# A change to a kernel

A Trainium2 kernel in raw Bass. Each change is traced through the code before it is run; then its result is given, and at the end why.

## The inputs

From the reference program:

~~~python
kernel_name = 'mk_decoder_postln_d1_seqx_r4_97d4a1'
~~~

The reference program's inputs, by name, type and shape:

~~~text
x: float32 [32, 128, 1024]
ctx_4096: float32 [32, 128, 1024]
L0_attn_wq: float32 [1024, 1024]
L0_attn_wk: float32 [256, 1024]
L0_attn_wv: float32 [256, 1024]
L0_attn_wo: float32 [1024, 1024]
L0_xattn_weight: float32 [128, 128, 3]
L0_ffn_A: float32 [8, 16, 1024]
L0_ffn_B: float32 [8, 1024, 16]
L0_ffn_Wr: float32 [8, 1024]
L0_ffn_br: float32 [8]
~~~

## The kernel

This version passes the check below. Parts that the changes do not touch are left out, as marked.

~~~python
from contextlib import ExitStack
import numpy as np
import concourse.bass as bass
from concourse import mybir
F32 = mybir.dt.float32
F32R = mybir.dt.float32r
ALU = mybir.AluOpType
ACT = mybir.ActivationFunctionType
AX = mybir.AxisListType
B, S, D = 32, 128, 1024
P = 128
KT = D // P
HEADS, KVH, DH = 32, 8, 32
NU = 2
NI = KVH // NU
NJ = HEADS // KVH
NC = NU * NJ
HALF = DH // 2
BANK = 512
KV = KVH * DH
NG = 3
SLOTS = NG * KT
R, H = 16, 8
HR = H * R
LOWW = HR + H
FFN_SCALE = float(H) * 2.0
LN_EPS = 1e-5
COS_EPS = 1e-8
MASKED = 1e30
TAPS = 3
CB = D // P
SIM_PAD = 16
SIM_TABLE = (0, 0, 1, 2, 2)
SB = 32
QB = S // SB
RUNS = [(-(-S * m // TAPS), S * (m + 1) // TAPS) for m in range(TAPS)]
EDGES = [RUNS[m][1] for m in range(TAPS - 1)]
assert [SIM_TABLE[2 * e + k] for e in range(2) for k in range(TAPS)] == \
    [(TAPS * c + k) // S for c in EDGES for k in range(TAPS)]
def after(t, per, k):
    return t * per + k
def arrivals(t, par):
    return (t - par) * (16 // 2) + 16
def wait(eng, sem, count):
    if isinstance(count, int) and count <= 0:
        return
    eng.wait_ge(sem, count)
def valid(t):
    return not isinstance(t, int) or 0 <= t < B
def at_step(t, n):
    return isinstance(t, int) and t == n
def steps(eng, step, first, last, lead, tail):
    lo, hi = first + lead, last - tail + 1
    assert lo % 2 == 0 and hi % 2 == 0
    for t in range(first, lo):
        step(t, t % 2)
    with eng.Fori(lo // 2, hi // 2) as i:
        step(i * 2, 0)
        step(i * 2 + 1, 1)
    for t in range(hi, last + 1):
        step(t, t % 2)
def later_weights(weights):
    lo = weights[:, NG * KT * BANK:2 * NG * KT * BANK]
    both = weights[:].rearrange("p (l m) -> p l m", l=2)
    rest = KT * D + D
    return (both[:, :, 0:KT * D].rearrange("p l (t n) -> p l t n", t=KT),
            both[:, :, KT * D:rest],
            lo[:, rest:rest + 2 * TAPS * P].rearrange("p (l n) -> p l n", l=2))
def build(nc, xT, x, ctx_in, wqkv, wo, wx, wa, wb, br, rope, mask, ident, out):
    ot_dram = nc.dram_tensor("ot_scratch", [B, P, D], F32, kind="Internal").ap()
    cs_dram = nc.dram_tensor("cs_scratch", [B, 2, D], F32, kind="Internal").ap()
    sim_dram = nc.dram_tensor("sim_scratch", [B, len(SIM_TABLE), D + SIM_PAD], F32, kind="Internal").ap()
    with ExitStack() as both:
        weights = both.enter_context(nc.sbuf_tensor("weights", [P, 2 * NG * KT * BANK], F32R))
        raw = both.enter_context(nc.sbuf_tensor("raw", [P, 2, D], F32))
        halves = both.enter_context(nc.sbuf_tensor("halves", [P, 2, 2, KT, S], F32R))
        wo_ps = [both.enter_context(nc.psum_tensor(f"wo_ps{n}", [P, BANK], F32)) for n in range(2)]
        xn0 = both.enter_context(nc.sbuf_tensor("xn0", [P, D], F32))
        kept = both.enter_context(nc.sbuf_tensor("kept", [P, D // 4 + BANK], F32))
        handoff = (
            xn0, [both.enter_context(nc.semaphore(f"xn_in{n}")) for n in range(2)],
            [both.enter_context(nc.semaphore(f"o_in{n}")) for n in range(2)],
            both.enter_context(nc.semaphore("o_hi")),
            both.enter_context(nc.semaphore("o_lo")),
            both.enter_context(nc.semaphore("wo_done")),
            [both.enter_context(nc.semaphore(f"ot_out{n}")) for n in range(NU)],
            both.enter_context(nc.semaphore("ot_read")),
            both.enter_context(nc.semaphore("sim_made")),
            both.enter_context(nc.semaphore("sim_out")),
            both.enter_context(nc.semaphore("added0")),
            both.enter_context(nc.semaphore("counted0")),
            both.enter_context(nc.sbuf_tensor("y0", [P, D], F32)),
            both.enter_context(nc.sbuf_tensor("stats0", [P, 2, 6], F32)),
            both.enter_context(nc.sbuf_tensor("xn1", [P, D], F32)),
            (kept[:, 0:D // 4], kept[:, D // 4:]))
        with ExitStack() as ctx:
            part1(nc, ctx, weights, raw, halves, wo_ps, handoff, xT, ctx_in, wqkv, wo, wx, wb,
                  rope, mask, ident, x, ot_dram, cs_dram, sim_dram)
        with ExitStack() as ctx:
            part2(nc, ctx, weights, raw, halves, wo_ps, handoff, x, wa, br, ident, ot_dram, sim_dram, out)
def part1(nc, ctx, weights, raw, halves, wo_ps, handoff, xT, ctx_in, wqkv, wo, wx, wb,
          rope, mask, ident, x, ot_dram, cs_dram, sim_dram):
    def sb(name, shape, dt=F32):
        return ctx.enter_context(nc.sbuf_tensor(name, shape, dt))
    def ps(name):
        return ctx.enter_context(nc.psum_tensor(name, [P, BANK], F32))
    def sem(name):
        return ctx.enter_context(nc.semaphore(name))
    w_sb = weights[:].rearrange("p (l g t n) -> p l g t n", l=2, g=NG, t=KT)
    xraw = raw[:].rearrange("p a (t s) -> p a t s", t=KT)
    xs = halves
    (xn0, xn_in, o_in, o_hi, o_lo, wo_done, ot_out, ot_read, sim_made, sim_out,
     added0, counted0, y0, stats0, xn1, kept) = handoff
    rope_t = sb("rope_t", [P, 2, 2, 1, DH])
    mask_t = sb("mask_t", [P, S])
    id_t = sb("id_t", [P, P])
    zero = sb("zero", [P, 1])
    rot1 = sb("rot1", [P, 2, BANK])
    rot2 = y0[:].rearrange("p (r n) -> p r n", r=2)
    qn = (xn0[:, BANK:D], xn0[:, 0:BANK])
    kx = [rot1[:, r, KV:BANK] for r in range(2)]
    v_new = sb("v_new", [P, 2, KV])
    v_t = sb("v_t", [P, 2, KV])
    qt = sb("qt", [P, NU, BANK])
    kt = sb("kt", [P, 2, KV])
    sm = sb("sm", [P, 2, BANK])
    smin = sb("smin", [P, 2, NI])
    pexp = sb("pexp", [P, 2, BANK])
    psum_row = sb("psum_row", [P, 2, NI])
    prec = sb("prec", [P, 2, NI])
    pn = sb("pn", [P, 2, BANK])
    blocks = sb("blocks", [P, NU, QB, NJ, NI, SB])
    pt = sb("pt", [P, NU, QB, NJ, NI, SB])
    ot = sb("ot", [P, NU, BANK])
    ctx_t = sb("ctx_t", [P, (CB + 1) * S])
    sq = xn1
    nb = sb("nb", [P, D])
    csum = sb("csum", [P, 2, CB])
    qkv_ps = wo_ps
    s_ps = [ps(f"s_ps{i}") for i in range(NI)]
    turn_ps = ps("turn_ps")
    pv_ps = ps("pv_ps")
    consts_in = sem("consts_in")
    w_in = [sem(f"w_in{n}") for n in range(8)]
    w_hi = sem("w_hi")
    w_lo = sem("w_lo")
    set_up = sem("set_up")
    x_in = [sem("x_in0"), sem("x_in1")]
    c_in = sem("c_in")
    x_hi = sem("x_hi")
    x_lo = sem("x_lo")
    qkv_done = sem("qkv_done")
    rope_read = sem("rope_read")
    roped = sem("roped")
    k_turned = sem("k_turned")
    kt_in = sem("kt_in")
    q_turned = sem("q_turned")
    qt_in = sem("qt_in")
    scored = sem("scored")
    masked = sem("masked")
    expd = sem("expd")
    inverted = sem("inverted")
    scaled = sem("scaled")
    v_in = sem("v_in")
    turned = sem("turned")
    p_in = [sem(f"p_in{u}") for u in range(NU)]
    pv_done = sem("pv_done")
    sq_done = sem("sq_done")
    nb_done = sem("nb_done")
    summed = sem("summed")
    cs_out = sem("cs_out")
    held = sem("held")
    later_in = [sem(f"later_in{n}") for n in range(3)]
    later_hi = sem("later_hi")
    later_lo = [sem("later_lo_dve"), sem("later_lo_pool")]
    cs_in = sem("cs_in")
    cs_edge = sem("cs_edge")
    root = sem("root")
    cos_step = sem("cos_step")
    LAST = B + 1
    LEAD, TAIL = 4, 4
    PERIOD = SLOTS // NC
    AHEAD = 4
    BEHIND = 2
    MOVES = 16 * QB * (QB + 1) // 2
    STAGES = 8
    WARM = 3
    WK = 2
    GP = KT // WK
    PIECES = NG * GP
    HD = D // 2
    block = ctx.enter_context(nc.Block())
    def stage(n):
        u, i = divmod(n % 4, NI // WK)
        home = (blocks, pt)[n % STAGES // 4]
        return home[:, u, i * 2:(i + 1) * 2].rearrange("p k j i q -> p k (j i q)")
    def w_piece(n, part):
        return w_sb[:, part, n // GP, (n % GP) * WK:(n % GP + 1) * WK, :]
    wo_sb, wb_sb, wx_sb = later_weights(weights)
    LATER = KT + 2
    BY_POOL = (1, 3, 5, 8, 9)
    landing = [raw[:, 1], ctx_t[:, 0:D], raw[:, 0]]
    def lands(n):
        return n % 3 if n < KT + 1 else 1
    def later_parts(n):
        src = landing[lands(n)]
        if n < KT:
            return [(src, wo_sb[:, 0, n], wo_sb[:, 1, n])]
        if n == KT + 1:
            return [(src, wb_sb[:, 0], wb_sb[:, 1])]
        return [(src[:, 0:TAPS * P], wx_sb[:, 0], wx_sb[:, 1])]
    def later_done(eng, n):
        by = n in BY_POOL
        wait(eng, later_lo[by], sum((m in BY_POOL) == by for m in range(n + 1)))
    QD = D // 4
    sqs, nbs, norm = nb[:, 0:QD + 1], nb[:, QD + 1:2 * QD + 1], nb[:, 2 * QD + 1:3 * QD + 2]
    own = rot1[:, 0, 0:QD]
    own_out = sem("own_out")
    right, ot_last = kept
    @block.sync
    def _(sp):
        def load_x(t, par):
            wait(sp, x_lo, after(t - 2, 2, 2))
            sp.dma_start(xraw[:, par], xT[t]).then_inc(x_in[par], 16)
        def load_ctx(t):
            wait(sp, sq_done, after(t - 1, 1, 1))
            wait(sp, nb_done, after(t - 1, 2, 2))
            first = ctx_in[t, 0, 0:1]
            sp.dma_start(ctx_t[:], bass.AP(tensor=first.tensor, offset=first.offset,
                                           ap=[[CB * S, P], [1, (CB + 1) * S]])).then_inc(c_in, 16)
        def move_v(t, par):
            wait(sp, pv_done, after(t - 2, NU, NU))
            wait(sp, rope_read, after(t, NG, 1))
            sp.dma_start(v_t[:, par], v_new[:, par]).then_inc(v_in, 16)
        def move_p(a, u):
            if at_step(a, 0):
                sp.wait_ge(set_up, 3)
            wait(sp, turned, after(a, NC, NJ * (u + 1)))
            if u == 1:
                wait(sp, pv_done, after(a - 1, NU, NU))
            for qb in range(QB):
                if at_step(a, B - 1) and u == 1 and qb == QB - 1:
                    continue
                for kb in range(qb + 1):
                    sp.dma_start(pt[kb * SB:(kb + 1) * SB, u, qb], blocks[qb * SB:(qb + 1) * SB, u, kb]
                                 ).then_inc(p_in[u], 16)
        def store_first_half(b):
            wait(sp, ot_read, after(b, NU, 1))
            sp.dma_start(ot_dram[b, :, 0:BANK], ot[:, 0]).then_inc(ot_out[0], 16)
        def store_later_half(b):
            wait(sp, ot_read, after(b, NU, 2))
            sp.dma_start(ot_dram[b, :, BANK:D], ot[:, 1]).then_inc(ot_out[1], 16)
        def load_later(n):
# ... lines 254 to 258 left out
            elif n == 2:
                wait(sp, o_lo, 2)
            else:
                later_done(sp, max(m for m in range(n) if lands(m) == lands(n)))
            dst, arrived = landing[lands(n)], later_in[lands(n)]
            if n < KT:
                sp.dma_start(dst, wo[:, n, :]).then_inc(arrived, 16)
            elif n == KT + 1:
                sp.dma_start(dst, wb).then_inc(arrived, 16)
            else:
                sp.dma_start(dst[:, 0:TAPS * P], wx).then_inc(arrived, 16)
        def load_o(t):
            wait(sp, x_lo, 2 * (B - 1 + t))
            if t == 1:
                later_done(sp, KT - 2)
            for u in range(NU):
                wait(sp, ot_out[u], after(t, 16, 16))
            sp.dma_start(raw[:, t], ot_dram[t]).then_inc(o_in[t], 16)
        def load_third_o():
            later_done(sp, KT)
            for u in range(NU):
                wait(sp, ot_out[u], after(2, 16, 16))
            sp.dma_start(raw[:, 0], ot_dram[2]).then_inc(o_in[0], 16)
        def load_sums():
            sums = cs_dram[0, 0, 0:1]
            sp.wait_ge(cs_out, 16 * B)
            sp.wait_ge(summed, B)
            for dst, at, width in ((sqs, 0, QD + 1), (nbs, D, QD)):
                sp.dma_start(dst, bass.AP(tensor=sums.tensor, offset=sums.offset + at,
                                          ap=[[2 * D, B], [QD, 4], [1, width]])).then_inc(cs_in, 16)
        def store_zeros():
            sp.wait_ge(set_up, 1)
            for row in range(2):
                sp.dma_start(sim_dram[:, row, 0:1], zero[0:B, :],
                             allow_slow_non_contiguous=True).then_inc(sim_out, 16)
        def store_sims():
            sp.wait_ge(sim_made, 1)
            sp.dma_start(sim_row(sim_dram, 2, 0), own).then_inc(own_out, 16)
            sp.wait_ge(sim_made, 2)
            for n, shift in ((0, 1), (1, 1), (3, 0), (4, 0)):
                sp.dma_start(sim_row(sim_dram, n, shift), right).then_inc(sim_out, 16)
        sp.dma_start(xraw[:, 0], xT[0]).then_inc(x_in[0], 16)
        for n in range(PIECES):
            wait(sp, w_lo, n - STAGES + 1)
            sp.dma_start(stage(n), wqkv[n // GP, :, (n % GP) * WK:(n % GP + 1) * WK, :]).then_inc(w_in[n % STAGES], 16)
            if n == GP + 1:
                sp.dma_start(rope_t[:], rope).then_inc(consts_in, 16)
                sp.dma_start(mask_t[:], mask).then_inc(consts_in, 16)
                sp.dma_start(id_t[:], ident).then_inc(consts_in, 16)
        load_x(1, 1)
        load_ctx(0)
        load_x(2, 0)
        store_zeros()
        def step(t, par):
            a, b, c = t - 1, t - 2, t - 3
            if valid(t + 1):
                if not at_step(t, 0) and not at_step(t, 1) and not at_step(t, 2):
                    load_x(t + 1, 1 - par)
                load_ctx(t + 1)
            if at_step(t, B - 2):
                load_o(0)
            if at_step(t, B - 1):
                load_later(1)
            if at_step(t, B):
                load_sums()
                load_later(5)
                load_later(6)
            if valid(a):
                move_v(a, 1 - par)
            if valid(b):
                move_p(b, 1)
            if valid(c) and not at_step(t, LAST):
                store_later_half(c)
            if at_step(t, LAST):
                store_first_half(b)
                store_sims()
            if at_step(t, B):
                load_later(7)
                load_later(8)
                load_o(1)
                wait(sp, q_turned, NU * B)
                sp.dma_start(xn0[:], x[0]).then_inc(xn_in[0], 16)
                sp.wait_ge(sq_done, B)
                sp.dma_start(xn1[:], x[1]).then_inc(xn_in[1], 16)
            if valid(a):
                wait(sp, pv_done, after(a - 1, NU, 1))
            if at_step(t, 1):
                load_x(3, 1)
            if valid(t):
                wait(sp, sq_done, after(t, 1, 1))
                wait(sp, summed, after(t, 1, 1))
                sums = cs_dram[t, 0, 0:1]
                sp.dma_start(bass.AP(tensor=sums.tensor, offset=sums.offset, ap=[[CB, P], [D, 2], [1, CB]]),
                             csum[:]).then_inc(cs_out, 16)
            if at_step(t, B - 1):
                load_later(2)
                load_later(3)
            if valid(a):
                move_p(a, 0)
            if at_step(t, B):
                load_later(9)
                load_third_o()
            if at_step(t, B - 2):
                load_later(0)
            if valid(b) and not at_step(t, LAST):
                store_first_half(b)
            if at_step(t, B):
                store_later_half(b)
            if at_step(t, B - 1):
                load_later(4)
        steps(sp, step, 0, LAST, LEAD, TAIL)
        sp.wait_ge(ot_out[0], 16 * B)
        sp.wait_ge(ot_out[1], 16 * (B - 1))
        sp.wait_ge(own_out, 16)
    @block.tensor
    def _(pe):
        def project(t, par, g, k):
            if g == 0 and k == 0:
                wait(pe, x_lo, after(t, 2, 2))
            if k == 0:
                wait(pe, rope_read, after(t, NG, g - 1))
            if isinstance(t, int) and t == 0 and k % WK == 0:
                pe.wait_ge(w_lo, g * GP + k // WK + 1)
            for n, (xl, wl) in enumerate(((0, 0), (0, 1), (1, 0))):
                mm = pe.matmul(qkv_ps[(par + g) % 2][:], xs[:, par, xl, k], w_sb[:, wl, g, k],
                               start=(k == 0 and n == 0), stop=(k == KT - 1 and n == 2))
            if k == KT - 1:
                mm.then_inc(qkv_done, 1)
        def turn_k(t, par):
            wait(pe, roped, after(t, NG, 1))
            wait(pe, qt_in, after(t - 1, NU, NU))
            for u in range(NU):
                mm = pe.transpose(turn_ps[:, u * P:(u + 1) * P], kx[par][:, u * P:(u + 1) * P], id_t[:])
            mm.then_inc(k_turned, 1)
        def turn_q(t, u):
            wait(pe, roped, after(t, NG, 2 + u))
            if u == 1:
                wait(pe, qt_in, after(t, NU, 1))
            else:
                wait(pe, kt_in, after(t, 1, 1))
            for j in range(NJ):
                mm = pe.transpose(turn_ps[:, j * P:(j + 1) * P], qn[u][:, j * P:(j + 1) * P], id_t[:])
            mm.then_inc(q_turned, 1)
        def score(a, par, u):
            wait(pe, qt_in, after(a, NU, u + 1))
            wait(pe, kt_in, after(a, 1, 1))
            wait(pe, masked, after(a, NC, NJ * u))
            for j in range(NJ):
                for i in range(NI):
                    rows = slice(i * DH, (i + 1) * DH)
                    mm = pe.matmul(s_ps[i][:, j * P:(j + 1) * P], qt[rows, u, j * P:(j + 1) * P],
                                   kt[rows, par, u * P:(u + 1) * P], start=True, stop=True,
                                   tile_position=(i * DH, 0))
            mm.then_inc(scored, 1)
        def weigh(a, par, u):
            wait(pe, p_in[u], after(a, MOVES, MOVES))
            if u == 0:
                wait(pe, v_in, after(a, 16, 16))
            wait(pe, ot_read, after(a, NU, u))
            for i in range(NI):
                g = NI * u + i
                mm = pe.matmul(pv_ps[32 * i:32 * i + 32, :].rearrange("d (j b q) -> d j b q", j=NJ, b=QB),
                               v_t[:, par, g * DH:(g + 1) * DH],
                               pt[:, u, :, :, i].rearrange("p b j q -> p j b q"), start=True, stop=True,
                               tile_position=(0, 32 * i))
            mm.then_inc(pv_done, 1)
        def project_out(t, n, k):
            if n == 0 and k == 0:
                wait(pe, o_lo, 2 * (t + 1))
            if t == 0 and n == 0:
                later_done(pe, k)
            if t == 0 and k == 0:
                wait(pe, rope_read, after(B - 1, NG, n + 2))
            if t == 1 and k == 0:
                wait(pe, added0, n + 1)
            for m, (ol, wl) in enumerate(((0, 0), (0, 1), (1, 0))):
                mm = pe.matmul(wo_ps[n][:], halves[:, t, ol, k], wo_sb[:, wl, k, n * BANK:(n + 1) * BANK],
                               start=(k == 0 and m == 0), stop=(k == KT - 1 and m == 2))
            if k == KT - 1:
                mm.then_inc(wo_done, 1)
        def step(t, par):
            a, b, c = t - 1, t - 2, t - 3
            if at_step(t, 0):
                pe.wait_ge(set_up, 2)
                for _ in range(WARM):
                    pe.matmul(s_ps[0][:], sm[:, 0, 0:P], sm[:, 0], start=True, stop=True)
                for s in range(SLOTS):
                    if s == 2 * KT:
                        pe.wait_ge(consts_in, 48)
                        turn_k(0, 0)
                    project(0, 0, s // KT, s % KT)
                turn_q(0, 0)
                for k in range(AHEAD):
                    project(1, 1, 0, k)
                return
            for s in range(SLOTS):
                if valid(a):
                    if s % (NJ * PERIOD) == 1:
                        score(a, 1 - par, s // (NJ * PERIOD))
                    if s == 9:
                        turn_q(a, 1)
                if s == 1 and valid(c) and not at_step(t, LAST):
                    weigh(c, 1 - par, 1)
                if s == 1 + NJ * PERIOD and valid(b):
                    weigh(b, par, 0)
                if s == 17 and at_step(t, LAST):
                    for k in range(KT):
                        project_out(1, 0, k)
                if s == 17 and (at_step(t, B) or at_step(t, LAST)):
                    weigh(b, par, 1)
                if valid(t):
                    if s == 17:
                        turn_k(t, par)
                    if s == 22:
                        turn_q(t, 0)
                    if not (at_step(t, 1) and s < AHEAD):
                        project(t, par, s // KT, s % KT)
                if at_step(t, B) and s % PERIOD > 0:
                    project_out(0, s % PERIOD - 1, s // PERIOD)
        steps(pe, step, 0, LAST, LEAD, TAIL)
    @block.vector
    def _(dve):
        def rotate(t, par, g):
            r = (par + g) % 2
            src, width = qkv_ps[r], KV if g == 0 else BANK
            tab = rope_t[:, 1 if g == 0 else 0]
            heads = width // DH
            wait(dve, qkv_done, after(t, NG, g + 1))
            wait(dve, roped, after(t, NG, g - 1))
            q3 = src[:, 0:width].rearrange("p (h d) -> p h d", d=DH)
            o1 = rot1[:, r, 0:width].rearrange("p (h d) -> p h d", d=DH)
            o2 = rot2[:, r, 0:width].rearrange("p (h d) -> p h d", d=DH)
            cos = tab[:, 0, 0].unsqueeze(1).broadcast_to([P, heads, DH])
            dve.tensor_tensor(o1, q3, cos, ALU.mult)
            sin = tab[:, 1, 0].rearrange("p (z d) -> p z d", z=2).unsqueeze(1).broadcast_to([P, heads, 2, HALF])
            first = src[:, HALF:HALF + 1]
            swapped = bass.AP(tensor=first.tensor, offset=first.offset,
                              ap=[list(first.ap[0]), [DH, heads], [-HALF, 2], [1, HALF]])
            ins = dve.tensor_tensor(o2.rearrange("p h (z d) -> p h z d", z=2), swapped, sin, ALU.mult)
            if g == 0:
                wait(dve, v_in, after(t - 1, 16, 0))
                ins = dve.tensor_copy(v_new[:, par], src[:, KV:2 * KV])
            ins.then_inc(rope_read, 1)
        def mask_min(a, c):
            u, j = divmod(c, NJ)
            wait(dve, scored, after(a, NU, u + 1))
            wait(dve, expd, after(a, NC, c - 1))
            dve.sem_inc(held)
            for i in range(NI):
                ins = dve.tensor_tensor_reduce(sm[:, c % 2, i * P:(i + 1) * P], s_ps[i][:, j * P:(j + 1) * P],
                                               mask_t[:], 1.0, 3e38, ALU.add, ALU.min, smin[:, c % 2, i:i + 1])
            ins.then_inc(masked, 1)
        def invert(a, c):
            wait(dve, expd, after(a, NC, c + 1))
            wait(dve, scaled, after(a, NC, c - 1))
            dve.reciprocal(prec[:, c % 2], psum_row[:, c % 2]).then_inc(inverted, 1)
        def turn_p(a, c):
            u, j = divmod(c, NJ)
            wait(dve, scaled, after(a, NC, c + 1))
            if j == 0:
                wait(dve, p_in[u], after(a, MOVES, 0))
            dve.transpose(blocks[:, u, :, j], pn[:, c % 2].rearrange("p (i b k) -> p b i k", i=NI, b=QB)
                          ).then_inc(turned, 1)
        def low_later(n):
            dve.wait_ge(later_hi, n + 1)
            for src, hi, lo in later_parts(n):
                ins = dve.tensor_tensor(lo, src, hi.bitcast(F32), ALU.subtract)
            ins.then_inc(later_lo[0], 1)
        def sum_neighbours(t):
            wait(dve, nb_done, after(t, 2, 2))
            wait(dve, cs_out, after(t, 16, 0))
            dve.tensor_reduce(csum[:, 1], nb[:].rearrange("p (j s) -> p j s", s=S), AX.X, ALU.add).then_inc(summed, 1)
        def neighbours_of_second():
            dve.wait_ge(c_in, 16 * 2)
            dve.wait_ge(summed, 1)
            dve.tensor_tensor(nb[:], ctx_t[:, 0:D], ctx_t[:, S:S + D], ALU.mult).then_inc(nb_done, 2)
        def add_first(half):
            cols = slice(half * BANK, (half + 1) * BANK)
            dve.wait_ge(wo_done, half + 1)
            dve.wait_ge(xn_in[0], 16)
            dve.wait_ge(roped, NG * B)
            dve.tensor_tensor(y0[:, cols], wo_ps[half][:], xn0[:, cols], ALU.add).then_inc(added0, 1)
            dve.wait_ge(added0, half + 1)
            dve.bn_stats(stats0[:, half], y0[:, cols]).then_inc(counted0, 1)
        def invert_norms():
            dve.wait_ge(root, 1)
            dve.tensor_scalar(norm, norm, COS_EPS, None, ALU.max).then_inc(cos_step, 1)
            dve.wait_ge(cos_step, 1)
            dve.reciprocal(norm, norm).then_inc(cos_step, 1)
        def cosine(m):
            value, total = ((own, sqs[:, 0:QD]), (right, nbs))[m]
            dve.wait_ge(cos_step, 2 + m)
            dve.tensor_tensor(value, norm[:, 0:QD], norm[:, m:QD + m], ALU.mult).then_inc(cos_step, 1)
            dve.wait_ge(cos_step, 3 + m)
            dve.tensor_tensor(value, value, total, ALU.mult).then_inc(sim_made, 1)
        for n in range(PIECES):
            dve.wait_ge(w_hi, n + 1)
            dve.tensor_tensor(w_piece(n, 1), stage(n), w_piece(n, 0).bitcast(F32), ALU.subtract).then_inc(w_lo, 1)
            if n == 2 * GP - 1:
                dve.wait_ge(consts_in, 48)
                rotate(0, 0, 0)
            if n == PIECES - 2:
                rotate(0, 0, 1)
        def step(t, par):
            a, b = t - 1, t - 2
            if at_step(t, 0):
                dve.wait_ge(x_hi, 2)
                dve.tensor_tensor(xs[:, 1, 1], xraw[:, 1], xs[:, 1, 0].bitcast(F32), ALU.subtract).then_inc(x_lo, 2)
                return
            for p in range(NC):
                if p == 0 and valid(a):
                    rotate(a, 1 - par, 2)
                if p == 0 and valid(b):
                    invert(b, NC - 1)
                if p == 5 and valid(t):
                    rotate(t, par, 1)
                if at_step(t, 1) and p == 4:
                    neighbours_of_second()
                if valid(a):
                    mask_min(a, p)
                if p > 0 and valid(a):
                    invert(a, p - 1)
                if at_step(t, 1) and p == 1:
                    sum_neighbours(0)
                if p == 3 and valid(t) and not at_step(t, 1) or at_step(t, 1) and p == 6:
                    sum_neighbours(t)
                if p < BEHIND and valid(b):
                    turn_p(b, NC - BEHIND + p)
                if p >= BEHIND and valid(a):
                    turn_p(a, p - BEHIND)
                if p == 2 and valid(t):
# ... lines 590 to 607 left out
    def _(act):
        def high_x(t, par):
            wait(act, x_in[par], arrivals(t, par))
            wait(act, qkv_done, after(t - 2, NG, NG))
            nc.scalar.copy(xs[:, par, 0], xraw[:, par]).then_inc(x_hi, 1)
        def square(t):
            wait(act, c_in, after(t, 16, 16))
            wait(act, cs_out, after(t, 16, 0))
            for j in range(CB):
                cols = slice(j * S, (j + 1) * S)
                ins = nc.scalar.activation(sq[:, cols], ctx_t[:, cols], ACT.Square, accum_out=csum[:, 0, j:j + 1])
            ins.then_inc(sq_done, 1)
        def copy_q(t, u):
            wait(act, q_turned, after(t, NU, u + 1))
            wait(act, scored, after(t - 1, NU, u + 1))
            nc.scalar.copy(qt[:, u], turn_ps[:]).then_inc(qt_in, 1)
        def copy_k(t, par):
            wait(act, k_turned, after(t, 1, 1))
            wait(act, scored, after(t - 2, NU, NU))
            nc.scalar.copy(kt[:, par], turn_ps[:, 0:KV]).then_inc(kt_in, 1)
        def exponent(a, c):
            wait(act, masked, after(a, NC, c + 1))
            wait(act, scaled, after(a, NC, c - 1))
            wait(act, inverted, after(a, NC, c - 1))
            for i in range(NI):
                ins = nc.scalar.activation(pexp[:, c % 2, i * P:(i + 1) * P], sm[:, c % 2, i * P:(i + 1) * P],
                                           ACT.Exp, bias=smin[:, c % 2, i:i + 1], scale=-1.0,
                                           accum_out=psum_row[:, c % 2, i:i + 1])
            ins.then_inc(expd, 1)
        def read_ot(a, u):
            wait(act, pv_done, after(a, NU, u + 1))
            if not (at_step(a, B - 1) and u == 1):
                wait(act, ot_out[u], after(a, 16, 0))
            nc.scalar.copy(ot_last if at_step(a, B - 1) and u == 1 else ot[:, u], pv_ps[:]).then_inc(ot_read, 1)
        def move_last_row():
            qb = QB - 1
            act.wait_ge(turned, NC * B)
            act.wait_ge(pv_done, NU * (B - 1))
            for kb in range(QB):
                act.dma_start(pt[kb * SB:(kb + 1) * SB, 1, qb], blocks[qb * SB:(qb + 1) * SB, 1, kb]
                              ).then_inc(p_in[1], 16)
        def high_later(n):
            act.wait_ge(qkv_done, after(B - 1, NG, min(n // (KT // 2), 2) + 1))
            parts = later_parts(n)
            arrived = [m for m in range(n + 1) if lands(m) == lands(n)]
            act.wait_ge(later_in[lands(n)], 16 * sum(len(later_parts(m)) for m in arrived))
            for src, hi, _ in parts:
                ins = nc.scalar.copy(hi, src)
            ins.then_inc(later_hi, 1)
# ... lines 657 to 660 left out
        def load_fourth_o():
            act.wait_ge(o_lo, 4)
            for u in range(NU):
                act.wait_ge(ot_out[u], 16 * 4)
            act.dma_start(raw[:, 1], ot_dram[3]).then_inc(o_in[1], 16)
        def take_root():
            act.wait_ge(cs_in, 16 * 2)
            act.wait_ge(cs_edge, 1)
            nc.scalar.activation(norm, sqs, ACT.Sqrt).then_inc(root, 1)
        def high_out(t):
            act.wait_ge(o_in[t], 16)
            act.wait_ge(qkv_done, after(B - 2 + t, NG, NG))
            nc.scalar.copy(halves[:, t, 0].rearrange("p t s -> p (t s)"), raw[:, t]).then_inc(o_hi, 1)
        def step(t, par):
            a, b, c = t - 1, t - 2, t - 3
            if at_step(t, 0):
# ... lines 677 to 680 left out
                return
            if valid(t) and not at_step(t, 1):
                square(t)
            for p in range(NC):
# ... lines 685 to 688 left out
                if p == 2 and valid(t + 1):
                    high_x(t + 1, 1 - par)
                if p == 3 and valid(c) and not at_step(t, LAST):
                    read_ot(c, 1)
                if p == 5 and valid(b) and not at_step(t, LAST):
                    read_ot(b, 0)
                if p == 7 and at_step(t, LAST):
# ... lines 696 to 726 left out
    def _(pool):
        def low_x(t, par, half):
            k = slice(half * KT // 2, (half + 1) * KT // 2)
            wait(pool, x_hi, after(t, 1, 1))
            pool.tensor_tensor(xs[:, par, 1, k], xraw[:, par, k], xs[:, par, 0, k].bitcast(F32),
                               ALU.subtract).then_inc(x_lo, 1)
        def neighbour(t, half):
            lo, hi = half * HD, (half + 1) * HD
            wait(pool, c_in, after(t, 16, 16))
            wait(pool, summed, after(t - 1, 1, 1))
            pool.tensor_tensor(nb[:, lo:hi], ctx_t[:, lo:hi], ctx_t[:, lo + S:hi + S], ALU.mult).then_inc(nb_done, 1)
        def add_k(t, par):
            r = par % 2
            wait(pool, rope_read, after(t, NG, 1))
            wait(pool, k_turned, after(t - 1, 1, 1))
            pool.tensor_tensor(kx[par], rot1[:, r, 0:KV], rot2[:, r, 0:KV], ALU.add).then_inc(roped, 1)
        def add_q(t, par, u):
            r = (par + 1 + u) % 2
            wait(pool, rope_read, after(t, NG, 2 + u))
            wait(pool, q_turned, after(t - 1, NU, u + 1))
            pool.tensor_tensor(qn[u][:], rot1[:, r], rot2[:, r], ALU.add).then_inc(roped, 1)
        def scale(a, c):
            wait(pool, inverted, after(a, NC, c + 1))
            wait(pool, turned, after(a, NC, c - 1))
            pool.tensor_tensor(pn[:, c % 2].rearrange("p (i s) -> p i s", i=NI),
                               pexp[:, c % 2].rearrange("p (i s) -> p i s", i=NI),
                               prec[:, c % 2].unsqueeze(2).broadcast_to([P, NI, S]), ALU.mult).then_inc(scaled, 1)
# ... lines 754 to 759 left out
        def low_later(n):
            pool.wait_ge(later_hi, n + 1)
            for src, hi, lo in later_parts(n):
                ins = pool.tensor_tensor(lo, src, hi.bitcast(F32), ALU.subtract)
            ins.then_inc(later_lo[1], 1)
        def low_out(t, half):
            cols = slice(half * HD, (half + 1) * HD)
            pool.wait_ge(o_hi, t + 1)
            hi, lo = (halves[:, t, part].rearrange("p t s -> p (t s)")[:, cols] for part in range(2))
            pool.tensor_tensor(lo, raw[:, t, cols], hi.bitcast(F32), ALU.subtract).then_inc(o_lo, 1)
        def step(t, par):
            a, b = t - 1, t - 2
# ... lines 772 to 777 left out
            for p in range(NC):
# ... lines 779 to 790 left out
                if at_step(t, 1) and p in (6, 7):
                    neighbour(2, p - 6)
                if p in (5, 7) and valid(t + 1) and not at_step(t, 1):
                    neighbour(t + 1, (p - 5) // 2)
                if at_step(t, B - 1):
# ... lines 796 to 807 left out
def sim_row(sim_dram, n, shift):
    row = sim_dram[0, n, 0:1]
    return bass.AP(tensor=row.tensor, offset=row.offset + shift,
                   ap=[[len(SIM_TABLE) * (D + SIM_PAD), B], [D // 4, 4], [1, D // 4]])
def part2(nc, ctx, weights, raw, halves, wo_ps, handoff, x, wa, br, ident, ot_dram, sim_dram, out):
    def sb(name, shape, dt=F32):
        return ctx.enter_context(nc.sbuf_tensor(name, shape, dt))
    def ps(name):
        return ctx.enter_context(nc.psum_tensor(name, [P, BANK], F32))
    def sem(name):
        return ctx.enter_context(nc.semaphore(name))
    wo_sb, wb_sb, wx_sb = later_weights(weights)
    wx_sb = wx_sb.rearrange("p l (k o) -> p l k o", k=TAPS)
    PB = 3
# ... lines 822 to 879 left out
    LAST = B + 2
    LEAD, TAIL = 6, 5
    UNITS = 2 * TAPS
    SLOTS2 = 2 * KT
    CONV_AT = (9, 11, 13, 15, 17, 20)
    FIRST_CONV_AT = (15, 16, 17, 18, 19, 20)
    LOWCHAIN = 2
    def ffn_place(t):
        return wo_ps if at_step(t, B - 2) else ffn_ps
    def conv_at(t):
        return FIRST_CONV_AT if at_step(t, 0) else CONV_AT
    block = ctx.enter_context(nc.Block())
    @block.sync
    def _(sp):
        def load_o(t, par):
            wait(sp, o_lo, after(t - 2, 2, 2))
            sp.dma_start(oraw[:, par], ot_dram[t]).then_inc(o_in[par], 16)
        def load_xn(t, par):
            wait(sp, added[0], after(t - 2, 2, 2))
            sp.dma_start(xn[par][:], x[t]).then_inc(xn_in[par], 16)
        def load_att(t, h):
            cols = slice(h * BANK, (h + 1) * BANK)
            wait(sp, prod_done, after(t - 1, UNITS, TAPS * (h + 1)))
            for (first, last), row in zip(RUNS, (0, 2, 3)):
                sp.dma_start(att[first:last, :, cols],
                             sim_dram[t, row, cols].unsqueeze(0).unsqueeze(0).broadcast_to([last - first, TAPS, BANK])
                             ).then_inc(att_in[h], 16)
            rows = sim_dram[t, 0:TAPS, cols]
            both_edges = bass.AP(tensor=rows.tensor, offset=rows.offset, ap=[[2 * (D + SIM_PAD), 2]] + [list(d) for d in rows.ap])
            sp.dma_start(att[EDGES[0]:EDGES[1] + 1:EDGES[1] - EDGES[0], :, cols], both_edges).then_inc(att_in[h], 16)
        sp.wait_ge(sim_out, 16 * 6)
        load_att(0, 0)
        load_att(0, 1)
        def step(t, par):
# ... lines 914 to 916 left out
            if at_step(t, 4):
                for u in range(NU):
                    sp.wait_ge(ot_out[u], 16 * B)
            if valid(t + 2) and not at_step(t, 0) and not at_step(t, 1):
                load_o(t + 2, par)
            if valid(t + 1) and not at_step(t, 0):
                load_xn(t + 1, 1 - par)
            if valid(t) and not at_step(t, 0):
                load_att(t, 0)
            if at_step(t, 1):
# ... lines 927 to 929 left out
            if valid(t - 3):
                wait(sp, normed[2], after(t - 3, 1, 1))
                sp.dma_start(out[t - 3], res[:, 1 - par]).then_inc(stored[1 - par], 16)
            if valid(t) and not at_step(t, 0):
                load_att(t, 1)
        steps(sp, step, 0, LAST, LEAD, TAIL)
        for par in range(2):
            sp.wait_ge(stored[par], 16 * B // 2)
    @block.tensor
    def _(pe):
        def project(t, par, n, k):
            if n == 0 and k == 0:
                wait(pe, o_lo, after(t, 2, 2))
            if k == 0:
                wait(pe, added[0], after(t - 1, 2, n + 1))
            for m, (ol, wl) in enumerate(((0, 0), (0, 1), (1, 0))):
                mm = pe.matmul(wo_ps[n][:], os_t[:, par, ol, k], wo_sb[:, wl, k, n * BANK:(n + 1) * BANK],
                               start=(k == 0 and m == 0), stop=(k == KT - 1 and m == 2))
            if k == KT - 1:
                mm.then_inc(wo_done, 1)
        def convolve(t, m):
            h, k = divmod(m, TAPS)
            wait(pe, prod_lo, after(t, UNITS, m + 1))
            if k == 0:
                wait(pe, added[1], after(t - 1, 2, h + 1))
            for n, (wl, xl) in enumerate(((0, 0), (1, 0), (0, 1))):
                mm = pe.matmul(conv_ps[h][:], wx_sb[:, wl, k], prods[:, m % PB, xl],
                               start=(k == 0 and n == 0), stop=(k == TAPS - 1 and n == 2))
            mm.then_inc(conv_done, 1)
        def turn_x2(t, par, n):
            if at_step(t, 0) and n == 0:
                pe.wait_ge(consts_in, 48)
            wait(pe, normed[1], after(t, 1, 1))
            if at_step(t, B - 2):
                pe.wait_ge(added[0], 2 * (B - 1) + n + 1)
            else:
                last = t - 2 if at_step(t, B - 1) else t - 1
                wait(pe, added[2], after(last, 2, n + 1))
            for k in range(NJ):
                c = (n * NJ + k) * P
                mm = pe.transpose(ffn_place(t)[n][:, k * P:(k + 1) * P], x2[:, par, c:c + P], id_t[:])
            mm.then_inc(x2_turned, 1)
        def reduce_rank(t):
            wait(pe, xt_in, after(t, 2, 2))
            for k in range(KT):
                mm = pe.matmul(ffn_place(t)[0][:, 0:LOWW], xt[:, k], wa_t[:, k * LOWW:(k + 1) * LOWW],
                               start=(k == 0), stop=(k == KT - 1))
            mm.then_inc(low_done, 1)
        def turn_low(t):
            wait(pe, gated_done, after(t, 1, 1))
            pe.transpose(ffn_place(t)[1][:, 0:S], gated[:], id_t[:]).then_inc(low_turned, 1)
        def expand(t):
            wait(pe, lt_lo, after(t, 1, 1))
            for n in range(2):
                for m, (ll, wl) in enumerate(((0, 0), (0, 1), (1, 0))):
                    mm = pe.matmul(ffn_place(t)[n][:], lt[:, ll], wb_sb[:, wl, n * BANK:(n + 1) * BANK],
                                   start=(m == 0), stop=(m == 2))
                mm.then_inc(ffn_done, 1)
        def step(t, par):
            o, c, f, z = t, t - 1, t - 2, t - 3
            for s in range(SLOTS2):
# ... lines 991 to 999 left out
                if valid(f):
                    if s in (11, 12):
                        turn_x2(f, par, s - 11)
                    if s == 14:
                        reduce_rank(f)
                if valid(o) and not at_step(o, 0) and not (at_step(o, 1) and s < KT):
                    project(o, par, s // KT, s % KT)
        steps(pe, step, 0, B - 1, LEAD, TAIL - 3)
# ... lines 1008 to 1025 left out
    def _(dve):
# ... lines 1027 to 1029 left out
        def add(t, par, n, half):
            cols = slice(half * BANK, (half + 1) * BANK)
            if n == 0:
                wait(dve, wo_done, after(t, 2, half + 1))
                if half == 0:
                    wait(dve, xn_in[par], arrivals(t, par))
                dst = yz[0][:, cols]
                ins = dve.tensor_tensor(dst, wo_ps[half][:], xn[par][:, cols], ALU.add)
            elif n == 1:
                wait(dve, conv_done, after(t, UNITS, TAPS * (half + 1)))
                wait(dve, normed[1], after(t - 1, 1, 1))
                dst = yz[1][:, cols]
                ins = dve.tensor_tensor(dst, conv_ps[half][:], x1[:, par, 1 + half * BANK:1 + (half + 1) * BANK], ALU.add)
            else:
                wait(dve, ffn_done, after(t, 2, half + 1))
                wait(dve, normed[2], after(t - 1, 1, 1))
                dst = y3[:, cols]
                ins = dve.scalar_tensor_tensor(dst, ffn_place(t)[half][:], FFN_SCALE, x2[:, par, cols], ALU.mult, ALU.add)
            ins.then_inc(added[n], 1)
        def count(t, n, half):
            src = y3 if n == 2 else yz[n]
            dve.wait_ge(added[n], after(t, 2, half + 1))
            dve.bn_stats(stats[n][:, half], src[:, half * BANK:(half + 1) * BANK]).then_inc(counted[n], 1)
        def average(t, n):
            dve.wait_ge(counted[n], after(t, 2, 2))
            dve.sem_inc(held)
            dve.bn_aggr(mv[n][:], stats[n][:]).then_inc(averaged[n], 1)
            dve.wait_ge(averaged[n], after(t, 1, 1))
            dve.tensor_scalar(nmean[n][:], mv[n][:, 0:1], -1.0, None, ALU.mult)
            dve.tensor_scalar(var[n][:], mv[n][:, 1:2], LN_EPS, None, ALU.add).then_inc(var_done[n], 1)
        def multiply(t, par, m):
            h, k = divmod(m, TAPS)
            if k == 0:
                wait(dve, att_in[h], after(t, 64, 64))
            wait(dve, prod_lo, after(t, UNITS, m - PB + 1))
            if m == 0:
                dve.wait_ge(normed[0], after(t, 1, 1))
            dve.tensor_tensor(prod[:, m % PB], att[:, k, h * BANK:(h + 1) * BANK],
                              x1[:, par, h * BANK + k:h * BANK + k + BANK], ALU.mult).then_inc(prod_done, 1)
        def route(t):
            if at_step(t, 0):
                dve.wait_ge(consts_in, 48)
            wait(dve, low_done, after(t, 1, 1))
            dve.tensor_tensor(logit[:], ffn_place(t)[0][:, HR:LOWW], br_t[:], ALU.add).then_inc(low_step, 1)
            dve.wait_ge(low_step, after(t, LOWCHAIN, 1))
            dve.tensor_reduce(nmax[:], logit[:], AX.X, ALU.max, negate=True).then_inc(gate_in, 1)
        def gate_low(t):
            wait(dve, gate_done, after(t, 1, 1))
            dve.reciprocal(grec[:], gsum[:]).then_inc(low_step, 1)
            dve.wait_ge(low_step, after(t, LOWCHAIN, 2))
            dve.scalar_tensor_tensor(gated[:].rearrange("p (h r) -> p h r", h=H),
                                     ffn_place(t)[0][:, 0:HR].rearrange("p (h r) -> p h r", h=H), grec[:],
                                     gate[:].unsqueeze(2).broadcast_to([P, H, R]),
                                     ALU.mult, ALU.mult).then_inc(gated_done, 1)
        def low_lt(t):
            wait(dve, lt_hi, after(t, 1, 1))
            dve.tensor_tensor(lt[:, 1], ffn_place(t)[1][:, 0:S], lt[:, 0].bitcast(F32), ALU.subtract).then_inc(lt_lo, 1)
        def step(t, par):
            c, f, z = t - 1, t - 2, t - 3
            if valid(c):
                if not at_step(c, 0):
                    add(c, 1 - par, 0, 1)
                    count(c, 0, 1)
# ... lines 1093 to 1109 left out
            if valid(c):
                multiply(c, 1 - par, 2)
            if valid(t) and not at_step(t, 0):
                add(t, par, 0, 0)
                count(t, 0, 0)
# ... lines 1115 to 1126 left out
        def finish(t):
            for half in range(2):
                add(t, t % 2, 2, half)
                count(t, 2, half)
            average(t, 2)
# ... lines 1132 to 1157 left out
    def _(act):
        def high_o(t, par):
            wait(act, o_in[par], arrivals(t, par))
            wait(act, wo_done, after(t - 2, 2, 2))
            nc.scalar.copy(os_t[:, par, 0].rearrange("p t s -> p (t s)"), oraw[:, par]).then_inc(o_hi, 1)
        def high_prod(t, m):
            wait(act, prod_done, after(t, UNITS, m + 1))
            wait(act, conv_done, after(t, UNITS, m - PB + 1))
            nc.scalar.copy(prods[:, m % PB, 0], prod[:, m % PB]).then_inc(prod_hi, 1)
        def normalise1(t, par):
            wait(act, shifted[0], after(t, 1, 1))
            nc.scalar.activation(x1[:, par, 1:D + 1], yz[0][:], ACT.Identity, bias=shift[0][:],
                                 scale=rstd[0][:]).then_inc(normed[0], 1)
        def normalise2(t, par):
            wait(act, shifted[1], after(t, 1, 1))
            nc.scalar.activation(x2[:, par], yz[1][:], ACT.Identity, bias=shift[1][:],
                                 scale=rstd[1][:]).then_inc(normed[1], 1)
        def copy_x2(t, n):
            wait(act, x2_turned, after(t, 2, n + 1))
            wait(act, low_done, after(t - 1, 1, 1))
            nc.scalar.copy(xt[:, n * NJ:(n + 1) * NJ].rearrange("p t s -> p (t s)"),
                           ffn_place(t)[n][:]).then_inc(xt_in, 1)
        def gates(t):
            wait(act, gate_in, after(t, 1, 1))
            wait(act, gated_done, after(t - 1, 1, 1))
            nc.scalar.activation(gate[:], logit[:], ACT.Exp, bias=nmax[:], accum_out=gsum[:]).then_inc(gate_done, 1)
        def high_lt(t):
            wait(act, low_turned, after(t, 1, 1))
            wait(act, ffn_done, after(t - 1, 2, 2))
            nc.scalar.copy(lt[:, 0], ffn_place(t)[1][:, 0:S]).then_inc(lt_hi, 1)
        def normalise3(t, par):
            wait(act, shifted[2], after(t, 1, 1))
            wait(act, stored[par], arrivals(t, par) - 16)
            nc.scalar.activation(res[:, par], y3[:], ACT.Identity, bias=shift[2][:], scale=rstd[2][:]).then_inc(normed[2], 1)
        def step(t, par):
            c, f, z = t - 1, t - 2, t - 3
            early = not at_step(t, 0) and not at_step(t, 1)
            if valid(t + 1) and early:
                high_o(t + 1, 1 - par)
# ... lines 1197 to 1241 left out
    def _(pool):
        def low_o(t, par, half):
            cols = slice(half * D // 2, (half + 1) * D // 2)
            wait(pool, o_hi, after(t, 1, 1))
            hi, lo = (os_t[:, par, part].rearrange("p t s -> p (t s)")[:, cols] for part in range(2))
            pool.tensor_tensor(lo, oraw[:, par, cols], hi.bitcast(F32), ALU.subtract).then_inc(o_lo, 1)
        def invert_root(t, n):
            wait(pool, var_done[n], after(t, 1, 1))
            wait(pool, normed[n], after(t - 1, 1, 1))
            pool.tensor_tensor(rstd[n][:], var[n][:], power[:], ALU.pow).then_inc(rstd_done[n], 1)
            pool.wait_ge(rstd_done[n], after(t, 1, 1))
            pool.tensor_tensor(shift[n][:], nmean[n][:], rstd[n][:], ALU.mult).then_inc(shifted[n], 1)
        def low_prod(t, m):
            wait(pool, prod_hi, after(t, UNITS, m + 1))
            pool.tensor_tensor(prods[:, m % PB, 1], prod[:, m % PB], prods[:, m % PB, 0].bitcast(F32),
                               ALU.subtract).then_inc(prod_lo, 1)
        pool.wait_ge(set_up, 3)
        def step(t, par):
            c, f, z = t - 1, t - 2, t - 3
            early = not at_step(t, 0) and not at_step(t, 1)
            if valid(c):
                invert_root(c, 0)
# ... lines 1264 to 1293 left out
def rope_tables():
    inv = np.float32(1.0) / np.float32(10000.0) ** (np.arange(0, DH, 2, dtype=np.float32) / np.float32(DH))
    angle = np.arange(S, dtype=np.float32)[:, None] * inv[None, :].astype(np.float32)
    cos = np.concatenate([np.cos(angle)] * 2, axis=1)
    sin = np.concatenate([-np.sin(angle), np.sin(angle)], axis=1)
    scale = np.array([-float(DH) ** -0.5, 1.0])
    tab = scale[None, :, None, None] * np.stack([cos, sin], axis=1)[:, None]
    return np.ascontiguousarray(tab.astype(np.float32).reshape(S, 2, 2, 1, DH))
def kernel(**inputs):
# ... lines 1303 to 1306 left out
    q = f["L0_attn_wq"].reshape(*heads, D).transpose(0, 2, 1, 3, 4).reshape(D, D)
    cols = np.concatenate([f["L0_attn_wk"], f["L0_attn_wv"], q]).reshape(NG, BANK, KT, P)
    low = np.concatenate([f["L0_ffn_A"].reshape(HR, D), f["L0_ffn_Wr"]]).reshape(LOWW, KT, P)
    keys = np.arange(S)
    arrays = {
        "xT": f["x"].reshape(B, S, KT, P).transpose(0, 3, 2, 1),
        "x": f["x"],
        "ctx": np.concatenate([f["ctx_4096"].transpose(0, 2, 1), np.zeros((B, 1, S), np.float32)], axis=1),
        "wqkv": cols.transpose(0, 3, 2, 1),
        "wo": f["L0_attn_wo"].reshape(D, *heads).transpose(2, 4, 1, 3, 0).reshape(P, KT, D),
        "wx": f["L0_xattn_weight"].transpose(1, 2, 0).reshape(S, TAPS * S),
# ... lines 1318 to 1326 left out
    args = [nc.dram_tensor(k, v.shape, mybir.dt.from_np(v.dtype), kind="ExternalInput").ap()
            for k, v in arrays.items()]
    out = nc.dram_tensor("out", (B, S, D), F32, kind="ExternalOutput").ap()
# ... lines 1330 to 1333 left out
~~~

## The check

Each version is built for the chip and then run in the instruction-level simulator with its race detector on. The run must end, and the outputs must be finite and agree with the reference within bounds. A version can fail by a data race, a semaphore race, a deadlock, NaN or inf, wrong values, a read of memory that it has not written, or a refusal by the build. The simulator fills memory that was never written with NaN and refuses most reads of bytes that still belong to an earlier tile. The race detector takes semaphore waits and drains, with what follows from them, as order. Queue order serves between TensorE's matmuls and transposes, except in the row-tile case below; on another engine it does not order a compute instruction's write after an earlier compute instruction's read, whatever the distance. It also counts as data races, when nothing orders them, two engines on one PSUM bank and 32-partition quadrant, reads included; two matmuls from different row tiles of one tiling mode into one bank and quadrant; and two Pool instructions in which different Q7 cores both read or both write the same 16 partitions, the cores being counted from each operand's start partition. A wait on an engine's compute instruction covers its earlier compute instructions. Most reads of SBUF or PSUM bytes last written under another tensor's name are refused, padding included.

## Change 1, to the kernel above

~~~diff
--- before.py
+++ after.py
@@ -150,6 +150,7 @@
     x_hi = sem("x_hi")
     x_lo = sem("x_lo")
     qkv_done = sem("qkv_done")
+    k_done = sem("k_done")
     rope_read = sem("rope_read")
     roped = sem("roped")
     k_turned = sem("k_turned")
@@ -379,9 +380,22 @@
                 wait(pe, rope_read, after(t, NG, g - 1))
             if isinstance(t, int) and t == 0 and k % WK == 0:
                 pe.wait_ge(w_lo, g * GP + k // WK + 1)
-            for n, (xl, wl) in enumerate(((0, 0), (0, 1), (1, 0))):
-                mm = pe.matmul(qkv_ps[(par + g) % 2][:], xs[:, par, xl, k], w_sb[:, wl, g, k],
-                               start=(k == 0 and n == 0), stop=(k == KT - 1 and n == 2))
+            bank = qkv_ps[(par + g) % 2]
+            if g == 0 and not at_step(t, 0):
+                part, first = divmod(k * 2, KT)
+                cols = slice(part * KV, (part + 1) * KV)
+                for kk in (first, first + 1):
+                    for n, (xl, wl) in enumerate(((0, 0), (0, 1), (1, 0))):
+                        mm = pe.matmul(bank[:, cols], xs[:, par, xl, kk], w_sb[:, wl, 0, kk, cols],
+                                       start=(kk == 0 and n == 0), stop=(kk == KT - 1 and n == 2))
+                if k == KT // 2 - 1:
+                    mm.then_inc(k_done, 1)
+            else:
+                for n, (xl, wl) in enumerate(((0, 0), (0, 1), (1, 0))):
+                    mm = pe.matmul(bank[:], xs[:, par, xl, k], w_sb[:, wl, g, k],
+                                   start=(k == 0 and n == 0), stop=(k == KT - 1 and n == 2))
+                if g == 0 and k == KT - 2:
+                    mm.then_inc(k_done, 1)
             if k == KT - 1:
                 mm.then_inc(qkv_done, 1)
         def turn_k(t, par):
@@ -483,7 +497,10 @@
             src, width = qkv_ps[r], KV if g == 0 else BANK
             tab = rope_t[:, 1 if g == 0 else 0]
             heads = width // DH
-            wait(dve, qkv_done, after(t, NG, g + 1))
+            if g == 0 and not at_step(t, 0):
+                wait(dve, k_done, after(t, 1, 1))
+            else:
+                wait(dve, qkv_done, after(t, NG, g + 1))
             wait(dve, roped, after(t, NG, g - 1))
             q3 = src[:, 0:width].rearrange("p (h d) -> p h d", d=DH)
             o1 = rot1[:, r, 0:width].rearrange("p (h d) -> p h d", d=DH)
@@ -496,6 +513,7 @@
                               ap=[list(first.ap[0]), [DH, heads], [-HALF, 2], [1, HALF]])
             ins = dve.tensor_tensor(o2.rearrange("p h (z d) -> p h z d", z=2), swapped, sin, ALU.mult)
             if g == 0:
+                wait(dve, qkv_done, after(t, NG, 1))
                 wait(dve, v_in, after(t - 1, 16, 0))
                 ins = dve.tensor_copy(v_new[:, par], src[:, KV:2 * KV])
             ins.then_inc(rope_read, 1)
~~~

### Trace

1. The hunks.
- Hunk 1: a new semaphore `k_done`.
- Hunk 2, `project` on TensorE: for g = 0 and t other than 0, the eight slots become two accumulation groups in one bank, `bank = qkv_ps[(par + g) % 2]`: columns 0:256 (K) in slots 0 to 3, columns 256:512 (V) in slots 4 to 7. `k_done` is incremented at k = 3, or at k = 6 of g = 0 when t = 0. The `qkv_done` increment stays at k = 7.
- Hunk 3, `rotate` on VectorE: for g = 0 and t other than 0 the first wait is `k_done >= t + 1` in place of `qkv_done >= 3t + 1`.
- Hunk 4, `rotate`: a wait `qkv_done >= 3t + 1` is added before the V copy.

2. The indices in hunk 2. KT = 8 and KV = 8 * 32 = 256. `part, first = divmod(k * 2, KT)` gives:
- k = 0, 1, 2, 3: part 0, first 0, 2, 4, 6, so kk runs 0 to 7 into columns 0:256.
- k = 4, 5, 6, 7: part 1, first 0, 2, 4, 6, so kk runs 0 to 7 into columns 256:512.
Each part has 8 * 3 = 24 matmuls, with `start` at kk = 0, n = 0 and `stop` at kk = 7, n = 2. The operand `w_sb[:, wl, 0, kk, cols]` is [128, 256] and the output `bank[:, cols]` is [128, 256] fp32, inside one 2 KiB bank. In `kernel`, `cols = np.concatenate([wk, wv, q])` puts K in the first 256 columns of group 0 and V in the next 256, so the split matches. Every product is formed once.

3. Does the second `start` spoil K? The Trainium skill, PSUM — Partial Sum Buffer, states that a first matmul clears the written-bits of the whole bank on its quadrants but leaves the data, and warns that two groups open together cannot both do so. The K group ends at k = 3 and the V group starts at k = 4, so they are not open together. No later matmul adds into columns 0:256 before the next `start` there. V's first matmul overwrites its own columns. The sums are right.

4. Are the weights in place for the wider slots? Slot k now reads kk up to 2k + 1, but only for t >= 1. TensorE's step 0 waits `pe.wait_ge(w_lo, g * GP + k // WK + 1)`, reaching 2 * 4 + 3 + 1 = 12 = PIECES, before `project(1, 1, 0, k)` is issued. `wait(pe, x_lo, after(t, 2, 2))` at k = 0 covers both halves of `xs` for that t, so all eight kk are written by then.

5. The count on `k_done`. For t = 0 the else branch increments at g = 0, k = 6: value 1. For t = 1 the loop `for k in range(AHEAD): project(1, 1, 0, k)` ends at k = 3: value 2; step 1 skips s < 4 and does not repeat it. For t = 15 the value is 16, for t = 31 it is 32. Inside `Fori` t is not an int, `at_step` is false and the split branch is taken. The wait `after(t, 1, 1)` = t + 1 is met only by the increment of t itself, since all come from TensorE in order. At t = 0, k = 6 and k = 7 increment on different matmuls; at t >= 1, k = 3 and k = 7 likewise. One increment each, counts agree.

6. Can the new waits hang? The V matmuls (k = 4 to 7) have no wait of their own, as all waits in `project` sit at k = 0 for t >= 1. The added `qkv_done >= 3t + 1` is the wait that stood at the head of the function, now two instructions later in the same VectorE stream. VectorE blocks on it no earlier than before, so no cycle is added.

7. What `rotate(t, par, 0)` reads after the weaker wait. With t = 1, par = 1: r = 1, `src = qkv_ps[1]`. It waits `k_done >= 2` and `roped >= after(1, 3, -1)` = 2, then issues `dve.tensor_tensor(o1, q3, cos, ALU.mult)` with `q3 = src[:, 0:width]`, columns 0:256 on all 128 partitions, and the second `tensor_tensor` on `swapped`, the same columns. Those bytes are complete at `k_done`. The call site for t >= 1 lies under `if p == 2 and valid(t):`, whose body is left out; only `rotate(0, 0, 0)` is printed, but `add_k` waits on `rope_read >= 3t + 1` for every t, which only the g = 0 `rotate` supplies among the printed lines.

8. What TensorE does to that bank meanwhile. Slots 4 to 7 write `qkv_ps[1][:, 256:512]` on 128 partitions, the same bank and all four quadrants. Is anything placing those 24 matmuls before or after the two reads?
- Matmuls before reads: the waits are `k_done`, raised at k = 3, and `roped`.
- For t = 1, `roped >= 2` is `add_q(0, 0, 0)`, which follows `rope_read >= 2` and so `qkv_done >= 2`, all before slot 0 of t = 1.
- Earlier VectorE waits in step 1 could carry order: `mask_min(0, p)` waits `scored >= 1`. `score(0, 0, 0)` is issued at s = 1 (PERIOD = 3, NJ * PERIOD = 12), and the V slots are s = 4 to 7, later. `scored >= 2` comes at s = 13 but is first awaited at c = 4, after p = 2.
- `invert` and `turn_p` at p <= 2 wait on `expd` and `scaled` for c <= 1, which descend from the score at s = 1.
- Reads before matmuls: the V slots wait on nothing; between s = 4 and s = 7 TensorE has no other wait, the next being `rope_read` at s = 8.
Neither direction is ordered.

9. A middle and the last trip. For t = 15, par = 1, bank 1: wait `k_done >= 16`, raised at s = 3; `score` and `weigh` at s = 1 are the latest other TensorE signals before s = 7, and `roped >= 44` belongs to t = 14. For t = 31 it is the same with `k_done >= 32` and `roped >= 92`. The same PSUM page of the Trainium skill states that two engines on one bank and quadrant collide even at disjoint columns, and says to guard by bank, not by address. The check counts this as a data race. The added `qkv_done` wait comes after the two reads and covers only the copy.

10. Remaining places. `tensor_copy(v_new[:, par], src[:, KV:2 * KV])` follows `qkv_done >= 3t + 1`, the last V matmul, so it is ordered. The next writer of the bank, g = 2, waits `rope_read >= 3t + 1` at k = 0; that increment is on the copy and covers the two earlier reads. `high_x` still waits on `qkv_done >= 3(t - 2) + 3`, unchanged in meaning. At t = 0 `rotate` keeps the old wait. One more semaphore is small growth.

11. Weighing. Indices, accumulation flags and semaphore counts are sound, and no deadlock is added. The one fault is that VectorE reads columns 0:256 of `qkv_ps[par]` with no order against TensorE's writes to columns 256:512 of the same bank and quadrants. The missing order does not depend on the schedule and first appears at t = 1 on `qkv_ps[1]`. The forecast is a data race reported as a PSUM bank conflict.

Verdict before the run: it fails with a data race (chance of passing: 4 in 100).

### Result

The version failed with a data race.

~~~text
PsumBankConflict: PSUM bank conflict (core 0): DVE READ(wo_ps1) and the earlier PE WRITE(wo_ps1) both use PSUM bank 1, partitions 0-31, and nothing orders them: the earlier instruction is PE instruction #145 and engine DVE is only synchronized with PE instructions through #121.
Prior Instruction I-702 :  PE Matmult out=[dt.float32@wo_ps1_set+256:[[512, 128], [1, 256]]] in=[dt.float32r@weights_set+3840:[[24576, 128], [1, 256]], dt.float32r@halves_set+3968:[[4096, 128], [1, 128]]] start_tensor_calc=False stop_tensor_calc=True tile_size=(128, 128) tile_position=(0, 0)  update:S[qkv_done]++1
Current Instruction I-2107 : DVE TensorTensor wait:S[roped]>=2 out=[dt.float32@rot1_set+512:[[1024, 128], [1, 256]]] in=[dt.float32@wo_ps1_set:[[512, 128], [1, 256]], dt.float32@rope_t_set+64:[[128, 128], [0, 8], [1, 32]]] op=AluOpType.mult 
~~~

## Trying a fix

Steps 8 and 9 found it: the DVE read of `wo_ps1` columns 0:256 waits `roped >= 2`, while PE #145, the last V matmul at offset 256 with `qkv_done`, lies past the #121 that DVE has synchronized with. V can take another bank. All eight are taken, so it can borrow the other `qkv_ps` bank between its two users.

~~~diff
--- before.py
+++ after.py
@@ -378,5 +378,5 @@
                 wait(pe, x_lo, after(t, 2, 2))
             if k == 0:
-                wait(pe, rope_read, after(t, NG, g - 1))
+                wait(pe, rope_read, after(t, NG, 1 if g == 1 and not at_step(t, 0) else g - 1))
             if isinstance(t, int) and t == 0 and k % WK == 0:
                 pe.wait_ge(w_lo, g * GP + k // WK + 1)
@@ -385,4 +385,8 @@
                 part, first = divmod(k * 2, KT)
                 cols = slice(part * KV, (part + 1) * KV)
+                if part == 1:
+                    bank = qkv_ps[(par + 1) % 2]
+                    if first == 0:
+                        wait(pe, rope_read, after(t, NG, 0))
                 for kk in (first, first + 1):
                     for n, (xl, wl) in enumerate(((0, 0), (0, 1), (1, 0))):
@@ -516,5 +520,6 @@
                 wait(dve, qkv_done, after(t, NG, 1))
                 wait(dve, v_in, after(t - 1, 16, 0))
-                ins = dve.tensor_copy(v_new[:, par], src[:, KV:2 * KV])
+                v_src = src if at_step(t, 0) else qkv_ps[(par + 1) % 2]
+                ins = dve.tensor_copy(v_new[:, par], v_src[:, KV:2 * KV])
             ins.then_inc(rope_read, 1)
         def mask_min(a, c):
~~~

K reads and V writes now use different banks. V starts after `rope_read >= 3t`, when g = 2 of t - 1 has been read; g = 1 starts after `rope_read >= 3t + 1`, when V has been copied. The risk is a deadlock: slot 8 now needs the `rotate` of g = 0, likely at p = 2, and its ScalarE and Pool predecessors, partly left out. The printed ones need only `score` at slot 1, so passing is likely. Chance of passing: 87 in 100.

The patched version passed the check.

The pass confirms that K and V in different banks are ordered and that the added waits do not deadlock here; the patched version was not run on a chip. It cures the fault and keeps the early K read. It gives up the overlap of g = 1 matmuls with the V copy. The forecast rested in part on left-out lines. The `rotate` that slot 8 needs also waits itself on `k_done` and `qkv_done`, which come from slots 3 and 7, before slot 8.

## Why change 1 failed

The Trainium skill, PSUM — Partial Sum Buffer, gives the rule: two engines on one bank and quadrant need ordering even at disjoint columns. Before the change, `wait(dve, qkv_done, after(t, NG, g + 1))` stood ahead of both K reads, so none started before k = 7.

On a chip, by that page, an overlap in time raises `PSUM_COLLISION` and readers mostly get wrong data (not run).

The trace in hindsight. Step 8 decided it, by finding no wait in either direction between the K reads and the V matmuls; step 9 supplied the rule. Step 4's "kk up to 2k + 1" holds only for slots 0 to 3; slots 4 to 7 run kk 0 to 7 again, as step 2 lists. Step 7 rested on left-out lines, the body of `if p == 2 and valid(t):`; the message shows the g = 0 read at t = 1, though not its place in the step. The patched version puts V in the other bank for t >= 1, so its pass does not test step 3's two groups in one bank. Step 10's account of the copy and of the next writer now applies per bank: g = 2 follows K, and g = 1 follows V.

To carry over. When a change lets VectorE or ScalarE start on part of a matmul result through an earlier semaphore, list every matmul still to be issued into the same PSUM bank and quadrant and check that a wait orders the read against them; disjoint columns do not separate them.
